# A change to a kernel

A Trainium2 kernel in raw Bass for eight cores. Each change is traced through the code before it is run; then its result is given, and at the end why.

## The inputs

From the reference program:

~~~python
kernel_name = 'mk_decoder_preln_d2_seqx_r8_c76c82'
~~~

The reference program's inputs, by name, type and shape, before any split over the cores:

~~~text
x: float32 [4, 256, 256]
ctx_512: float32 [4, 1601, 64]
L0_attn_W_qkvz: float32 [256, 12288]
L0_attn_W_ba: float32 [256, 64]
L0_attn_conv_w: float32 [8192, 4]
L0_attn_dt_bias: float32 [32]
L0_attn_A_log: float32 [32]
L0_attn_norm_weight: float32 [128]
L0_attn_W_out: float32 [4096, 256]
L0_xattn_Wq: float32 [2048, 256]
L0_xattn_w_kc_q: float32 [16, 128, 192]
L0_xattn_w_kc_kv: float32 [16, 128, 64]
L0_xattn_W_qr: float32 [16, 192, 64]
L0_xattn_W_kr: float32 [16, 64, 64]
L0_xattn_Wo: float32 [256, 2048]
L0_ffn_w_gate: float32 [1024, 256]
L0_ffn_w_up: float32 [1024, 256]
L0_ffn_w_down: float32 [256, 1024]
L1_attn_Wq: float32 [256, 256]
L1_attn_Wk: float32 [64, 256]
L1_attn_Wv: float32 [64, 256]
L1_attn_Wp: float32 [256, 256]
L1_xattn_Wq: float32 [256, 256]
L1_xattn_Wkv_expand: float32 [512, 64]
L1_xattn_Wout: float32 [256, 256]
L1_ffn_gate_weight: float32 [64, 256]
L1_ffn_w_gate: float32 [64, 256, 96]
L1_ffn_w_up: float32 [64, 256, 96]
L1_ffn_w_down: float32 [64, 96, 256]
~~~

## The kernel

This version passes the check below. Parts that the changes do not touch are left out, as marked.

~~~python
from contextlib import ExitStack
import concourse.bass as bass
import concourse.mybir as mybir
F32, BF16 = mybir.dt.float32, mybir.dt.bfloat16
ALU = mybir.AluOpType
ACT = mybir.ActivationFunctionType
AX_X = mybir.AxisListType.X
P = 128
CORES = 8
B, SEQ, D = 4, 256, 256
KD = D // P
C = SEQ // P
OWN = C - 1
HALVES = CORES // B
BANK = 512
NEG = -3.0e38
class Shared:
    def __init__(self, nc, ctx):
        self.nc, self.ctx = nc, ctx
        self.x = self.sb("x", [P, C, D])
        self.xnT = self.sb("xnT", [P, KD, SEQ])
        self.ident = self.sb("ident", [P, 4, P])
        self.neghalf = self.sb("neghalf", [P, 16])
        self.sems = []
        self.bank = ctx.enter_context(nc.psum_tensor("bank", [P, 8, BANK], F32))
    def sb(self, name, shape):
        return self.ctx.enter_context(self.nc.sbuf_tensor(name, shape, F32))
    def sem(self, name):
        self.sems.append(self.nc.alloc_semaphore(name=name))
        return self.sems[-1]
    def end_layer(self):
        self.nc.clear_and_free_semaphores(self.sems)
        self.nc.all_engine_barrier()
        self.sems = []
def start(nc, m, x, ident4, fetch, fetch_small):
    s_load = m.sem("st_load")
    with nc.Block() as block:
        @block.sync
# ... lines 39 to 49 stand in the diff
def layer_norm(nc, m, tag, tiles, fetch=None):
    s_stat, s_mv, s_eps, s_rstd, s_xn, s_tr, s_copied = (
        m.sem(f"{tag}_{n}") for n in ("stat", "mv", "eps", "rstd", "xn", "tr", "copied"))
    n, t0 = len(tiles), tiles[0]
    with ExitStack() as tmp:
        def sb(name, shape):
            return tmp.enter_context(nc.sbuf_tensor(f"{tag}_{name}", shape, F32))
        stat, mv = sb("stats", [P, C, 6]), sb("meanvar", [P, C, 2])
        vare, rstd = sb("vare", [P, C]), sb("rstdv", [P, C])
        xn = sb("xnorm", [P, C, D])
        with nc.Block() as block:
            if fetch is not None:
                @block.sync
                def _(sp):
                    fetch(sp)
            @block.vector
            def _(dve):
                for t in tiles:
                    nc.vector.bn_stats(stat[:, t, :], m.x[:, t, :]).then_inc(s_stat, 1)
                for j, t in enumerate(tiles):
                    dve.wait_ge(s_stat, j + 1)
                    nc.vector.bn_aggr(mv[:, t, :], stat[:, t, :]).then_inc(s_mv, 1)
                dve.wait_ge(s_mv, n)
                nc.vector.tensor_scalar(vare[:, t0:t0 + n], mv[:, t0:t0 + n, 1], 1e-5, None, ALU.add).then_inc(s_eps, 1)
                dve.wait_ge(s_rstd, 1)
                for t in tiles:
# ... lines 76 to 98 left out
HK, GR, HW = 16, 2, P
HV = HK * GR
TAPS = 4
J = 4
ROUNDS = HK // J
NT = J * C
QKV = (2 + GR) * HW
ZW = GR * HW
POOL = {"w": KD * J * QKV, "raw": (2 + GR) * J * (TAPS - 1 + SEQ), "ct0": (2 + GR) * J * SEQ, "z0": NT * GR * HW,
        "wz": KD * J * ZW}
class Pool:
    def __init__(self, m):
        self.t = m.sb("pool", [P, sum(POOL.values())])
    def part(self, name):
        names = list(POOL)
        at = sum(POOL[n] for n in names[:names.index(name)])
        return self.t[:, at:at + POOL[name]]
class DeltaGates:
    ROWS = ROUNDS * GR * C * J
    def __init__(self, nc, m, ctx, d, gates):
        self.nc, self.m, self.d, self.gates = nc, m, d, gates
        self.s = {n: m.sem(f"dg_{n}") for n in (
            "in ba t beta abs rl ex u den ln e0 num dd rd n2 lp sp ea g al cum eg out lay turned p0 r1 p1 r2").split()}
        def sb(name, shape, dt=F32):
            return ctx.enter_context(nc.sbuf_tensor(f"dg_{name}", shape, dt))
        self.w = sb("w", [P, KD, 2 * HV])
        self.dt, self.alog, self.ea = sb("dt", [P, HV]), sb("alog", [P, HV]), sb("ea", [P, HV])
        self.upper = sb("upper", [P, P])
        (self.t, self.beta, self.ab, self.rl, self.ex, self.u, self.den, self.ln, self.e0, self.sp, self.g, self.al,
         self.eg) = (sb(n, [P, C, HV]) for n in "t beta ab rl ex u den ln e0 sp g al eg".split())
        self.lay = sb("lay", [P, ROUNDS, C, GR, J])
        self.parts = sb("parts", [self.ROWS, 3, P], BF16)
        self.rest = sb("rest", [self.ROWS, 2, P])
# ... lines 132 to 143 stand in the diff
        for n in range(C):
            for k in range(KD):
                last = nc.tensor.matmul(m.bank[:, 0, 2 * HV * n:2 * HV * n + 2 * HV], m.xnT[:, k, P * n:P * n + P],
                                        self.w[:, k, :], start=(k == 0), stop=(k == KD - 1))
        last.then_inc(self.s["ba"], 1)
    def tensor_sums(self, pe):
        pe.wait_ge(self.s["g"], 1)
        self.nc.tensor.matmul(self.m.bank[:, 7, 0:C * HV], self.upper[:], self.g[:].rearrange("p t h -> p (t h)"),
                              start=True, stop=True).then_inc(self.s["cum"], 1)
    def tensor_rows(self, pe):
        pe.wait_ge(self.s["lay"], C + 1)
        self.nc.tensor.transpose(self.turned, self.lay[:].rearrange("p e c r j -> p (e c r j)"),
                                 self.m.ident[:, 0, :]).then_inc(self.s["turned"], 1)
    def vector(self, dve):
        v, s = self.nc.vector, self.s
        t, ab, ex, u, den, e0, ln = self.t, self.ab, self.ex, self.u, self.den, self.e0, self.ln
        dve.wait_ge(s["in"], 64)
        dve.wait_ge(s["beta"], 1)
        v.tensor_tensor(t[:], self.ba[:, :, 1, :], self.dt[:].unsqueeze(1).to_broadcast([P, C, HV]), ALU.add).then_inc(s["t"], 1)
        dve.wait_ge(s["t"], 1)
        v.scalar_tensor_tensor(out=ab[:], in0=t[:], scalar=-1.0, in1=t[:], op0=ALU.mult, op1=ALU.max).then_inc(s["abs"], 1)
        v.tensor_scalar(self.rl[:], t[:], 0.0, None, ALU.max).then_inc(s["rl"], 1)
        dve.wait_ge(s["ex"], 1)
        v.tensor_scalar(u[:], ex[:], 1.0, None, ALU.add).then_inc(s["u"], 1)
        dve.wait_ge(s["u"], 1)
        v.tensor_scalar(den[:], u[:], 1.0, None, ALU.subtract).then_inc(s["den"], 1)
# ... lines 170 to 184 left out
        v.tensor_tensor(self.sp[:], ln[:], self.rl[:], ALU.add).then_inc(s["sp"], 1)
# ... lines 186 to 200 left out
        for q, a in enumerate((self.beta, self.eg)):
            for c in range(C):
                v.tensor_copy(self.gates[:, :, q, c::C, :],
                              a[:, c, :].rearrange("p (e j r) -> p e j r", j=J, r=GR)).then_inc(s["out"], 1)
    def scalar(self, act):
        a, s = self.nc.scalar, self.s
        act.wait_ge(s["ba"], 1)
        a.activation(self.beta[:], self.ba[:, :, 0, :], ACT.Sigmoid).then_inc(s["beta"], 1)
        act.wait_ge(s["in"], 64)
        a.activation(self.ea[:], self.alog[:], ACT.Exp).then_inc(s["ea"], 1)
        act.wait_ge(s["abs"], 1)
        a.activation(self.ex[:], self.ab[:], ACT.Exp, scale=-1.0).then_inc(s["ex"], 1)
        act.wait_ge(s["u"], 1)
        a.activation(self.ln[:], self.u[:], ACT.Ln).then_inc(s["ln"], 1)
        act.wait_ge(s["g"], 1)
        a.activation(self.al[:], self.g[:], ACT.Exp, scale=-1.0).then_inc(s["al"], 1)
        act.wait_ge(s["cum"], 1)
        a.activation(self.eg[:], self.cum, ACT.Exp, scale=-1.0).then_inc(s["eg"], 1)
        act.wait_ge(s["turned"], 1)
        a.activation(self.parts[:, 0], self.turned, ACT.Copy).then_inc(s["p0"], 1)
class Count:
    def __init__(self, sem, names):
        self.sem, self.n = sem, len(names)
        self.index = {name: k for k, name in enumerate(names)}
        assert len(self.index) == self.n
    def credit(self):
        return 2 * self.n
    def after(self, e, name):
# ... lines 229 to 248 stand in the diff
    PR = GR * J // 2
    BLOCKS = [(r, t) for r in range(2) for t in range(2)]
    CH = range(2 + GR)
    NCH = len(CH)
    FRONT = [("kk", c) for c in range(C)] + [("qk", c) for c in range(C)] + [("k",)]
    def two(*name):
        return [name + (c, bank) for c in range(C) for bank in range(2)]
    PJ = [("p", ch, hf) for ch in CH for hf in range(2)]
    FRONT += [("v", g) for g in range(4)] + [("n", c) for c in range(C)] + PJ[:2] + [("pad", 0)] + PJ[2:4]
    FILL = dict(zip(range(1, TOP), PJ[4:] + [("z", 0)]))
    LEVEL_JOBS = two("y", 0)
    for l in range(1, TOP):
        LEVEL_JOBS += two("t1", l) + two("x", l) + [FILL[l], ("pad", l)] + two("y", l)
    LEVEL_JOBS += [("t1", TOP, c) for c in range(C)] + two("x", TOP)
    TAIL = [(n, h) for n in ("u0", "s", "o0", "ks", "qs") for h in range(GR)] + [("z", 1), ("u1", 0), ("u1", 1), ("z", 2)]
    TAIL += [("o1", 0), ("o1", 1), ("sr",)] + [("xt", 0, h) for h in range(GR)] + [("z", 3), ("ss",), ("out", 0), ("out", 1)]
    TAIL += [("a", g) for g in range(2)]
    TAIL += [("xt", 1, h) for h in range(GR)] + [("a", g) for g in range(2, 4)] + [("out", 2), ("out", 3)]
    ZJ = [("z", q) for q in range(4)]
    SUMS = [("sr",), ("ss",)] + [("a", g) for g in range(4)]
    PROJ = PJ + ZJ + SUMS
    RING = FRONT + LEVEL_JOBS + TAIL
    RING += [("pad", TOP + n) for n in range(-len(RING) % 8)]
    assert len(RING) % 8 == 0
    FOLD_A = dict(enumerate([PJ[0], PJ[2]] + [FILL[l] for l in range(1, TOP)] + [("z", 1)]))
    FOLD_B = dict(enumerate([PJ[3]] + [("pad", l) for l in range(1, TOP)] + [("z", 2), ("sr",), ("z", 3)], 1))
    assert list(FOLD_A) == list(range(fold.PAIRS)) and list(FOLD_B) == list(range(1, fold.STEPS))
    FOLD_READ = {job: (fold.read_a, i + 1) for i, job in FOLD_A.items()}
    FOLD_READ.update((job, (fold.read_b, i)) for i, job in FOLD_B.items())
    EARLY = 2
    V_PROJ = [("conv", ch, i, j) for ch in CH for i in range(1, TAPS) for j in range(J)]
    A_PROJ = [("raw", ch, hf) for ch in CH for hf in range(2)]
# ... lines 281 to 283 left out
    V = [n for c in range(C) for n in [("n", h, c) for h in range(GR)] + [("w0", c)]]
    V += [("a", h, c) for c in range(C) for h in range(GR)]
    V += [("x0", c) for c in range(C)] + [("kd", h) for h in range(GR)] + [("v", g) for g in range(4)]
    V_AHEAD = ["ss"] + [("e", g) for g in range(4)]
    for l in range(1, TOP):
        V += [("t1", l, c) for c in range(C)] + [("x", l, c) for c in range(C)]
    V += [("t1", TOP, c) for c in range(C)] + ["yd"]
    V += [("u0", h) for h in range(GR)] + [("o0", h) for h in range(GR)] + [("ks", h) for h in range(GR)]
    V += [("qs", h) for h in range(GR)] + [(n, 0, h) for h in range(GR) for n in ("r2", "ms")]
    V += [("u1", h) for h in range(GR)] + [("o1", h) for h in range(GR)]
    V += [(n, 1, h) for h in range(GR) for n in ("r2", "ms")] + [("x+", q) for q in range(4)]
    A = [("y", l, c) for l in range(TOP) for c in range(C)]
    A.insert(A.index(("y", 4, 0)), "zs")
    A += ["yd"]
    A += [("y", TOP, c) for c in range(C)] + [("s", h) for h in range(GR)]
    A += [(n, c, h) for c in range(C) for n in ("sq", "xt") for h in range(GR)]
    G_AHEAD = ["r", "nk", "rq", "r2", "c2"] + [("ec", g) for g in range(4)]
    G = ["xi"] + [("r", h) for h in range(GR)]
    G += [(n, 0, h) for h in range(GR) for n in ("rp", "xn")]
    G += [("xg", h) for h in range(GR)] + [(n, 1, h) for h in range(GR) for n in ("rp", "xn")]
    MAT = [j for j in RING if j not in PROJ and j[0] != "pad"]
    pj, vj, aj = (Count(m.sem(f"dn_proj_{n}"), s) for n, s in (("pe", PJ + ZJ), ("dve", V_PROJ), ("act", A_PROJ)))
    qj = Count(m.sem("dn_sums_pe"), SUMS)
    pm, vm, am, gm = (Count(m.sem(f"dn_mat_{n}"), s) for n, s in (("pe", MAT), ("dve", V), ("act", A), ("pool", G)))
    zj = Count(m.sem("dn_gate_act"), ZJ)
    gh = Count(m.sem("dn_ahead_act"), AHEAD)
# ... lines 310 to 317 stand in the diff
        if n == "k":
            return vm, ("kd", 1)
        if n in ("kk", "qk"):
            return vm, ("n" if n == "kk" else "a", GR - 1, job[1])
        if n == "n":
            return vm, ("x0", job[1])
        if n in ("t1", "x") and job[1] < TOP:
            return vm, job[:3]
        if job[:2] == ("y", TOP - 1):
            return (am if job[2] == 0 else vm), "yd"
        if n == "y":
            return am, job[:3]
        if job[:2] == ("x", TOP):
            return am, ("y", TOP, job[2])
        if n in ("s", "xt"):
            return am, job
        if n == "out":
            return vm, ("x+", job[1])
        return vm, job
    FIRST = dict(zip(PJ + ZJ, [1, 2, 3, 4, 5, 6, 7, 0, 1, 2, 3, 4]))
    def bank_of(job):
        return RING.index(job) % 8
    def bank_in(e, job):
        return FIRST[job] if first(e) else bank_of(job)
    fold.bank_a = {i: bank_of(job) for i, job in FOLD_A.items()}
    fold.bank_b = {i: bank_of(job) for i, job in FOLD_B.items()}
    def rounds(eng, front, project, rest, gates_ahead):
        project(0, 0)
        gates_ahead(0, 0)
        for e in range(ROUNDS):
            front(e, e % 2)
            if not last_round(e):
                project(e + 1, 1 - e % 2)
            rest(e, e % 2)
    def first(e):
        return e == 0
    def last_round(e):
        return e == ROUNDS - 1
# ... lines 356 to 369 stand in the diff
        ct = [pool.part("ct0").rearrange("p (c j t) -> p c j t", c=NCH, j=J), sb("ct1", [P, NCH, J, SEQ])]
        z = [pool.part("z0").rearrange("p (t r n) -> p t r n", t=NT, r=GR), sb("z1", [P, NT, GR, HW])]
        xg = sb("xg", [P, GR, NT, HW])
        ssv, rr, = sb("ssv", [P, 2, NT]), sb("rr", [P, 2, NT])
        nk, rq, r2 = sb("nk", [P, NT]), sb("rq", [P, NT]), sb("r2", [P, NT])
        c2 = sb("c2", [P, NT, GR])
        E = sb("E", [P, 4, 4, P])
        sq = raw[:, 0:2, :, TAPS - 1:]
        Ec = sb("Ec", [P, 4, 4, P])
        sqx = Ec
        halves = Ec[:].rearrange("p g j n -> p (g j n)").rearrange("p (b c r m n) -> p b c r m n", b=2, c=C, r=2, m=PR)
        T1, Y = halves[:, 0], halves[:, 1]
        MT = sb("MT", [P, 4, 4, P])
        xn = MT
        AT = sb("AT", [P, 4, 4, P])
        xT = sb("xT", [P, 4, 4, P])
        flat = xT[:].rearrange("p g j n -> p (g j n)")
        X = flat[:, 0:1024].rearrange("p (c m t n) -> p c m t n", c=C, m=PR, t=2)
        T6 = flat[:, 1024:1536].rearrange("p (c m n) -> p c m n", c=C, m=PR)
        Yf = sb("Y", [P, C, PR, 2, P])
        vp = sb("vp", [P, GR, NT, HW])
        kd = sb("kd", [P, GR, J, HW])
        U = sb("U", [P, GR, J, HW])
        S = sb("S", [HW, GR, J, HW])
        R = sb("R", [P, GR, J, HW])
        srow = R[:, 0].rearrange("p j n -> p (j n)")
        ks = sb("ks", [P, GR, J, HW])
        os_ = ks
        qs = sb("qs", [P, GR, J, HW])
        ssx, rx = sb("ssx", [P, GR, C, J]), sb("rx", [P, GR, C, J])
        def four(bank):
            return m.bank[:, bank, :].rearrange("p (j n) -> p j n", j=J)
        def cols(a):
            return a.unsqueeze(2).to_broadcast([P, 4, P])
        N64 = P // 2
        def half(n):
            return slice(N64 * n, N64 * n + N64)
        def pair(bank):
            return m.bank[:, bank:bank + 2, 0:PR * N64].rearrange("p b (m n) -> p b m n", m=PR)
        def full(c, h, j):
            return Yf[:, c, (J * h + j) // 2, j % 2, :]
# ... lines 411 to 422 stand in the diff
                        sp.wait_ge(pj.sem, pj.after(e - 1, ZJ[-1]))
                        sp.dma_start(wz, d["dn_wz"][e]).then_inc(s_wz, 16)
                    sp.wait_ge(qj.sem, qj.after(e - 1, ("a", 3)))
                    for n in range(3):
                        sp.dma_start(rows[n:n + 1, :], first_gates.parts[4 * J * e:4 * J * e + 4 * J, n, :]).then_inc(s_rows, 16)
                    if not last_round(e):
                        sp.wait_ge(pj.sem, pj.after(e, PJ[-1]))
                        sp.dma_start(w, d["dn_w"][e + 1]).then_inc(s_w, 16)
                    else:
                        sp.wait_ge(pj.sem, pj.after(e, PJ[-1]))
                        for i in range(2):
                            fold.load(sp, i)
                        sp.wait_ge(vj.sem, vj.after(e, LAST_CONV))
                        sp.wait_ge(qj.sem, qj.after(e, ("sr",)))
                        for i in range(2, fold.SLOTS):
                            fold.load(sp, i)
                    sp.wait_ge(pm.sem, pm.after(e - 1, ("out", 3)))
                    sp.dma_start(wo[:], d["dn_wo"][e]).then_inc(s_wo, 16)
                for i in range(fold.SLOTS, fold.PAIRS):
                    sp.wait_ge(fold.s_b, i - 2)
                    fold.load(sp, i)
            @block.tensor
            def _(pe):
                pe.sem_inc(pj.sem, pj.credit())
                pe.sem_inc(qj.sem, qj.credit())
                pe.sem_inc(pm.sem, pm.credit())
                first_gates.tensor_logits(pe)
                def take(job, e, now):
                    n = RING.index(job)
                    if first(e) and job in PROJ:
# ... lines 453 to 456 left out
                    while (RING[k] not in FOLD_READ if last_round(r) and RING[k] in PROJ else
                           RING[k][0] == "pad" and not (last_round(r) and RING[k] in FOLD_READ)):
# ... lines 459 to 478 left out
                def gate_job(e, s, job):
                    if first(e):
# ... lines 481 to 484 left out
                    pe.wait_ge(s_wz, e * 16 + 16)
                    bank = take(job, e, e - 1)
                    for c in range(C):
                        for k in range(KD):
                            last = nc.tensor.matmul(m.bank[:, bank, ZW * c:ZW * c + ZW],
                                                    m.xnT[:, k, P * c:P * c + P], wz[:, k, job[1], :],
                                                    start=(k == 0), stop=(k == KD - 1))
                    last.then_inc(pj.sem, 1)
                def gates_ahead(e, s):
# ... lines 494 to 496 left out
                    pe.wait_ge(s_pad, 3)
                    sum_rows(e)
                    sum_columns(e)
                    for g in range(4):
                        decay_rows(e, g)
                def decay_rows(e, g):
                    bank = take(("a", g), e, e - 1)
                    if first(e):
                        for had in [n for n in SUMS[:2 + g] if bank_of(n) == bank]:
                            if had == ("sr",):
                                pe.wait_ge(gh.sem, gh.after(0, had))
                            else:
                                pe.wait_ge(vh.sem, vh.after(0, "ss" if had == ("ss",) else ("e", had[1])))
                    pe.wait_ge(s_rows, 48 * (e + 1))
                    nc.tensor.matmul(m.bank[:, bank, :], ones3[:], rows[:, J * P * g:J * P * g + J * P],
                                     start=True, stop=True).then_inc(qj.sem, 1)
                def sum_rows(e):
                    bank = take(("sr",), e, e - 1)
                    pe.wait_ge(gh.sem, gh.after(e, ("sq", 1)))
                    for i in range(4):
                        last = nc.tensor.matmul(m.bank[32 * i:32 * i + 32, bank, :], ones[:],
                                                sq[:, i // 2, 2 * (i % 2):2 * (i % 2) + 2, :], start=True, stop=True)
                    last.then_inc(qj.sem, 1)
                def sum_columns(e):
                    bank = take(("ss",), e, e - 1)
                    pe.wait_ge(gh.sem, gh.after(e, ("sr",)))
                    for i in range(4):
# ... lines 524 to 533 stand in the diff
                            for had in [p for p in PJ[:n] if FIRST[p] == bank]:
                                pe.wait_ge(aj.sem, aj.after(0, ("raw",) + had[1:]))
                            if bank == 7:
                                pe.wait_ge(first_gates.s["eg"], 1)
                            if bank == 0:
                                pe.wait_ge(first_gates.s["r1"], 1)
                        _, ch, hf = job
                        for a in range(2):
                            for k in range(KD):
                                last = nc.tensor.matmul(m.bank[:, bank, SEQ * a:SEQ * a + SEQ],
                                                        w[:, k, 2 * hf + a, HW * ch:HW * ch + HW], m.xnT[:, k, :],
                                                        start=(k == 0), stop=(k == KD - 1))
                        last.then_inc(pj.sem, 1)
                def front(e, s):
                    q, k = ct[s][:, 0], ct[s][:, 1]
                    pe.wait_ge(sj.sem, sj.after(e, ("silu", 1)))
                    for c in range(C):
                        bank = take(("kk", c), e, e)
                        for j in range(J):
                            last = nc.tensor.matmul(m.bank[:, bank, P * j:P * j + P], k[:, j, P * c:P * c + P],
                                                    k[:, j, P * c:P * c + P], start=True, stop=True)
                        last.then_inc(pm.sem, 1)
                    for c in range(C):
                        bank = take(("qk", c), e, e)
                        for j in range(J):
                            last = nc.tensor.matmul(m.bank[:, bank, P * j:P * j + P], k[:, j, P * c:P * c + P],
# ... lines 560 to 572 left out
                    for c in range(C):
                        bank = take(("n", c), e, e)
                        pe.wait_ge(vm.sem, vm.after(e, ("w0", c)))
                        nc.tensor.matmul(m.bank[:, bank, 0:2 * PR * 32], swap[:], w0[:, c].rearrange("p m n -> p (m n)"),
# ... lines 577 to 582 left out
                def folded(i):
                    e = ROUNDS - 1
                    if i in FOLD_A:
                        fold.first_products(pe, i, take(FOLD_A[i], e, e))
                    if i in FOLD_B:
                        fold.second_products(pe, i, take(FOLD_B[i], e, e))
                def rest(e, s):
# ... lines 590 to 706 left out
                    pe.wait_ge(s_wo, e * 16 + 16)
# ... lines 708 to 733 left out
                rounds(pe, front, lambda e, s: project(e, PJ if first(e) else []), rest, gates_ahead)
            @block.scalar
            def _(act):
# ... lines 737 to 742 left out
                act.wait_ge(s_pad, 1)
                first_gates.scalar(act)
# ... lines 745 to 757 left out
                def silu(e, s, ch):
                    act.wait_ge(vj.sem, vj.after(e, ("conv", ch, TAPS - 1, J - 1)))
# ... lines 760 to 767 left out
                def raw_copy(e, ch, hf):
                    act.wait_ge(vj.sem, vj.after(e - 1, ("conv", ch, TAPS - 1, J - 1)))
                    act.wait_ge(pj.sem, pj.after(e, ("p", ch, hf)))
                    nc.scalar.activation(raw[:, ch, 2 * hf:2 * hf + 2, TAPS - 1:],
                                         m.bank[:, bank_in(e, ("p", ch, hf)), :].rearrange("p (j t) -> p j t", j=2),
                                         ACT.Copy).then_inc(aj.sem, 1)
                def first_tap(e, s, ch):
                    if ch == 0:
                        act.wait_ge(s_cw[s], (e - s) * 8 + 16)
                        act.wait_ge(pm.sem, pm.after(e - 2, ("qs", GR - 1)))
                    act.wait_ge(aj.sem, aj.after(e, ("raw", ch, 1)))
                    for j in range(J):
                        last = nc.scalar.activation(ct[s][:, ch, j], raw[:, ch, j, 0:SEQ], ACT.Copy,
                                                    scale=cw[s][:, j, ch, 0:1])
                    last.then_inc(tj.sem, 1)
                def project(e, s):
                    for ch in CH if first(e) else CH[:EARLY]:
# ... lines 785 to 789 left out
                def rest(e, s):
# ... lines 791 to 796 left out
                    act.wait_ge(s_pad, 4)
# ... lines 798 to 805 left out
                    if not more:
                        act.wait_ge(pj.sem, pj.after(e, ZJ[-1]))
                        for i in range(2):
                            fold.copy_first(act, i)
                    for l in range(TOP):
                        if not more and l:
                            fold.copy_first(act, l + 1)
# ... lines 813 to 817 left out
                        for c in range(C):
                            src = pair_of(("y", l, c))
                            if l < TOP - 1:
                                nc.scalar.activation(Y[:, c], src, ACT.Copy).then_inc(am.sem, 1)
                            else:
                                nc.scalar.activation(Y[:, c, 1], src[:, 1], ACT.Copy).then_inc(am.sem, 1)
# ... lines 824 to 833 left out
                    src = pair_of(("y", TOP - 1, 0))
                    for r, t in BLOCKS:
                        last = nc.scalar.activation(Yf[half(r), 0, :, t, half(r)], src[half(t), r], ACT.Copy)
                    last.then_inc(am.sem, 1)
                    for c in range(C):
                        src = pair_of(("x", TOP, c))
                        nc.scalar.activation(Yf[half(0), c, :, :, half(1)].rearrange("p m t n -> p t m n"), src[half(0)],
# ... lines 841 to 855 left out
                    def turned(c):
                        for h in range(GR):
                            nc.scalar.activation(xT[:, 2 * h + c], bank(("xt", c, h)), ACT.Copy,
                                                 scale=nw[:, 0:1]).then_inc(am.sem, 1)
# ... lines 860 to 863 left out
                    else:
                        fold.copy_first(act, TOP + 1)
# ... lines 866 to 877 left out
            def _(pool):
                t = nc.gpsimd
                t.memset(raw[:, :, :, 0:TAPS - 1], 0.0).then_inc(s_pad, 1)
                t.memset(ones[:], 1.0).then_inc(s_pad, 1)
                pool.wait_ge(s_pad, 2)
                t.memset(ones3[:], 1.0).then_inc(s_pad, 1)
                pool.wait_ge(s_pad, 3)
                t.memset(Yf[half(1), :, :, :, half(0)], 0.0).then_inc(s_pad, 1)
                pool.wait_ge(s_pad, 4)
                pool.sem_inc(gm.sem, gm.credit())
                pool.sem_inc(ph.sem, ph.credit())
                pool.wait_ge(s_cst, 48)
                def scaled_decays(e):
                    beta = gates[:, e, 0]
# ... lines 892 to 896 left out
                    t.tensor_scalar(rq[:], rr[:, 0], float(HW) ** -0.5, None, ALU.mult).then_inc(ph.sem, 1)
# ... lines 898 to 908 left out
                    x = X.rearrange("p c m t n -> p (c m t) n")
                    t.tensor_copy(x, eye.unsqueeze(1).to_broadcast([P, 2 * C * PR, N64])).then_inc(gm.sem, 1)
                def rest(e, s):
                    for h in range(GR):
                        pool.wait_ge(vm.sem, vm.after(e, ("ks", h)))
                        t.tensor_tensor(R[:, h], vp[:, h, 1::C, :], ks[:, h], ALU.subtract).then_inc(gm.sem, 1)
                    def rms(c, h):
                        pool.wait_ge(vm.sem, vm.after(e, ("ms", c, h)))
                        t.tensor_tensor(rx[:, h, c], ssx[:, h, c], m.neghalf[:, 0:4], ALU.pow).then_inc(gm.sem, 1)
                        pool.wait_ge(gm.sem, gm.after(e, ("rp", c, h)))
                        t.tensor_tensor(xn[:, 2 * h + c], xg[:, h, c::C, :], cols(rx[:, h, c]), ALU.mult).then_inc(gm.sem, 1)
                    for h in range(GR):
                        rms(0, h)
                    for h in range(GR):
                        pool.wait_ge(vm.sem, vm.after(e, ("o1", h)))
                        pool.wait_ge(am.sem, am.after(e, "zs"))
                        t.tensor_tensor(xg[:, h, 1::C, :], os_[:, h], z[s][:, 1::C, h, :], ALU.mult).then_inc(gm.sem, 1)
                    for h in range(GR):
                        rms(1, h)
                    if not last_round(e):
                        scaled_decays(e + 1)
                rounds(pool, front, lambda e, s: None, rest, lambda e, s: scaled_decays(e))
            @block.vector
            def _(dve):
                t = nc.vector
# ... lines 934 to 940 stand in the diff
                    if i == 1:
                        dve.wait_ge(tj.sem, tj.after(e, ("tap", ch)))
                    for j in heads:
                        if i > 1:
                            dve.wait_ge(vj.sem, vj.after(e, ("conv", ch, i - 1, j)))
                        t.scalar_tensor_tensor(out=ct[s][:, ch, j], in0=raw[:, ch, j, i:i + SEQ],
                                               scalar=cw[s][:, j, ch, i:i + 1], in1=ct[s][:, ch, j],
                                               op0=ALU.mult, op1=ALU.add).then_inc(vj.sem, 1)
                def half_taps(e, s, numbers):
                    for n in numbers:
                        tap(e, s, n // 6, 1 + n % 6 // 2, (2 * (n % 2), 2 * (n % 2) + 1))
                def project(e, s):
                    dve.wait_ge(s_cw[s], (e - s) * 8 + 16)
                    if first(e):
                        half_taps(e, s, range(24))
                def source(e, name):
# ... lines 957 to 962 stand in the diff
                        src = bank(("kk", c))
                        for h in range(GR):
                            dve.wait_ge(ph.sem, ph.after(e, ("ec", SG.index((h, c)))))
                            t.tensor_tensor(MT[:, GR * c + h], src, Ec[:, 2 * h + c], ALU.mult).then_inc(vm.sem, 1)
                        dve.wait_ge(vm.sem, vm.after(e, ("n", GR - 1, c)))
                        for r in range(2):
                            last = t.tensor_tensor(w0[half(r), c], MT[half(r), GR * c:GR * c + GR].rearrange("p g j n -> p (g j) n")
                                                   [:, :, N64 * r + 1:N64 * r + N64:2],
                                                   masks[half(r), 0, 0:32].unsqueeze(1).to_broadcast([N64, 2 * PR, 32]),
                                                   ALU.mult)
                        last.then_inc(vm.sem, 1)
                    for c in range(C):
                        triangle(c)
                    for c in range(C):
                        src = bank(("qk", c))
                        for h in range(GR):
                            t.tensor_tensor(AT[:, 2 * h + c], src, E[:, 2 * h + c], ALU.mult).then_inc(vm.sem, 1)
                    dve.wait_ge(gm.sem, gm.after(e, "xi"))
                    for c in range(C):
                        dve.wait_ge(pm.sem, pm.after(e, ("n", c)))
                        x = X[:, c].rearrange("p m t n -> p (m t) n")[:, :, 0::2]
                        src = m.bank[:, bank_of(("n", c)), 0:2 * PR * 32].rearrange("p (m n) -> p m n", n=32)
                        t.tensor_tensor(x, x, src, ALU.subtract).then_inc(vm.sem, 1)
                    src = bank(("k",))
                    for h in range(GR):
                        t.tensor_tensor(kd[:, h], src, E[:, 2 * h, :, P - 1:P].to_broadcast([P, 4, P]),
# ... lines 989 to 997 left out
                def decays(e, numbers):
                    dve.wait_ge(ph.sem, ph.after(e - 1, ("ec", 3)))
                    for g in numbers:
                        h, c = SG[g]
                        dve.wait_ge(qj.sem, qj.after(e, ("a", g)))
                        src = m.bank[:, bank_of(("a", g)), :]
                        t.tensor_tensor_scan(E[:, 2 * h + c].rearrange("p j n -> p (j n)"), src,
# ... lines 1005 to 1009 left out
                def rest(e, s):
                    eg = gates[:, e, 1]
                    def bank(name):
                        return source(e, name)
                    def ahead(*numbers, folded=()):
                        if not last_round(e):
                            half_taps(e + 1, 1 - s, numbers)
                        else:
                            for i in folded:
                                fold.copy_second(dve, i)
                    if last_round(e):
                        dve.wait_ge(pm.sem, pm.after(e - 1, ("qs", GR - 1)))
                        fold.copy_second(dve, 1)
# ... lines 1023 to 1025 left out
                    for l in range(1, TOP):
                        for c in range(C):
                            t.tensor_tensor(T1[:, c], pair_of(("t1", l, c)),
                                            masks[:, l, :].unsqueeze(1).unsqueeze(1).to_broadcast([P, 2, PR, N64]),
# ... lines 1030 to 1041 left out
                    src = pair_of(("y", TOP - 1, 1))
                    for r, b in BLOCKS:
                        last = t.tensor_copy(Yf[half(r), 1, :, b, half(r)], src[half(b), r])
# ... lines 1045 to 1057 left out
                    def mean_square(c, h):
                        t.tensor_reduce(ssx[:, h, c], sqx[:, 2 * h + c], AX_X, ALU.add).then_inc(vm.sem, 1)
                        dve.wait_ge(vm.sem, vm.after(e, ("r2", c, h)))
                        t.tensor_scalar(ssx[:, h, c], ssx[:, h, c], 1.0 / HW, 1e-6, ALU.mult, ALU.add).then_inc(vm.sem, 1)
# ... lines 1062 to 1085 left out
L, LR, CQ, KW = 64, 64, 192, P
# ... lines 1087 to 1090 left out
class LatentFold:
    PAIRS, STEPS, SLOTS = PAIRS, PAIRS + 2, 4
    def __init__(self, nc, m, d, pool):
        self.nc, self.m, self.d = nc, m, d
        self.wfold = pool.part("ct0").rearrange("p (i k h a n) -> p i k h a n", i=PAIRS, k=KD, h=2, a=2)
        self.wouts = pool.part("wz").rearrange("p (i n) -> p i n", i=PAIRS)
# ... lines 1097 to 1104 left out
        self.s_w = [m.sem(f"fold_w{n}") for n in range(self.SLOTS)]
# ... lines 1106 to 1111 left out
    def load(self, eng, i):
        n = i % self.SLOTS
        eng.dma_start(self.low[n][self.rows(i)], self.d["mla_low"][i]).then_inc(self.s_w[n], 16)
        eng.dma_start(self.tall[n], self.d["mla_tall"][i]).then_inc(self.s_w[n], 16)
    def first_products(self, pe, i, bank):
        nc, m = self.nc, self.m
        pe.wait_ge(self.s_w[i % self.SLOTS], i // self.SLOTS * 32 + 32)
# ... lines 1119 to 1156 left out
    def copy_second(self, dve, i):
# ... lines 1158 to 1162 left out
        if i >= 2:
            src = bank[:, n, 2 * L:2 * L + KD * 2 * L].rearrange("p (k h n) -> p k h n", k=KD, h=2)
            for a in range(2):
                last = t.tensor_copy(self.wfold[:, i - 2, :, :, a, :], src)
        last.then_inc(self.read_b, 1)
def latent_attention(nc, m, tag, d, pool, fold, fetch_later):
# ... lines 1169 to 1187 left out
    with ExitStack() as tmp:
        def sb(name, shape, dt=F32):
            return tmp.enter_context(nc.sbuf_tensor(f"mla_{name}", shape, dt))
# ... lines 1191 to 1193 left out
        wfold, wouts = fold.wfold, fold.wouts
# ... lines 1195 to 1199 left out
        def fetch(sp):
            for dst, src in ((key, "ctxT"), (cosT, "cosT"), (sw, "swT"), (sinT, "sinT")):
                for rows, at in halves:
                    sp.dma_start(dst[rows], d["mla_" + src][:, at:at + HALF]).then_inc(s_kin, 16)
        layer_norm(nc, m, tag, range(C), fetch)
# ... lines 1205 to 1257 left out
        assert 2 * LT * PER * P <= sum(POOL.values()) - POOL["wz"]
# ... lines 1259 to 1397 left out
class MlpWeights:
# ... lines 1399 to 1403 left out
    def load(self, eng):
        for dst, src in ((self.gate, "f0_gate"), (self.up, "f0_up"), (self.down, "f0_down")):
            eng.dma_start(dst[:], self.d[src]).then_inc(self.loaded, 16)
# ... lines 1407 to 1459 left out
G, GH, HD = 4, 4, 16
WIDE_HD = 32
class AttentionWeights:
    def __init__(self, nc, ctx, tag, d, names):
        self.names = {n: d[f"{tag}_{n}"] for n in names.split()}
        self.held = {n: ctx.enter_context(nc.sbuf_tensor(f"{tag}_{n}", list(src.shape), F32))
                     for n, src in self.names.items()}
        self.loaded = nc.alloc_semaphore(name=f"{tag}_loaded")
    def load(self, eng):
        for n, src in self.names.items():
            eng.dma_start(self.held[n][:], src).then_inc(self.loaded, 16)
# ... lines 1471 to 1495 left out
def causal_attention(nc, m, norm, tag, weights, mask, mask_loaded, context, keys_of):
# ... lines 1497 to 1507 left out
    with ExitStack() as tmp:
        def sb(name, shape):
            return tmp.enter_context(nc.sbuf_tensor(f"{tag}_{name}", shape, F32))
# ... lines 1511 to 1523 left out
        def score(g):
            first = GH if g == 1 else 0
            at = SEQ if g == 3 else 0
            return m.bank[:, first:first + GH, at:at + SEQ]
# ... lines 1528 to 1696 left out
EXPERTS, TOP, EW = 64, 8, 96
# ... lines 1698 to 1728 left out
def experts(nc, m, norm, w, out, s_out):
    s_gu, s_sg, s_wg, s_h, s_ht, s_htc, s_y, s_x = (
        m.sem(f"moe_{n}") for n in ("gu", "sg", "wg", "h", "ht", "htc", "y", "x"))
    s_lg, s_cp, s_mx, s_rep, s_sel, s_sub, s_exp, s_em, s_sum, s_rec, s_w = (
        m.sem(f"rt_{n}") for n in ("lg", "cp", "mx", "rep", "sel", "sub", "exp", "em", "sum", "rec", "w"))
    layer_norm(nc, m, norm, [OWN])
    with ExitStack() as tmp:
        def sb(name, shape):
            return tmp.enter_context(nc.sbuf_tensor(f"moe_{name}", shape, F32))
# ... lines 1738 to 1746 left out
        with nc.Block() as block:
# ... lines 1748 to 1810 left out
            def _(pool):
                pool.wait_ge(s_w, 1)
# ... lines 1813 to 1820 left out
            def _(dve):
# ... lines 1822 to 1838 left out
                nc.vector.tensor_scalar(weight[:], em[:], rec[:], None, ALU.mult).then_inc(s_w, 1)
# ... lines 1840 to 1847 left out
def program(nc, d, out):
    with ExitStack() as ctx:
# ... lines 1850 to 1852 left out
        fold = LatentFold(nc, m, d, pool)
        delta_attention(nc, m, "ln1", d, pool, fold)
        m.end_layer()
        with ExitStack() as late:
# ... lines 1857 to 1869 left out
            latent_attention(nc, m, "ln2", d, pool, fold, fetch_later)
# ... lines 1871 to 1883 left out
def kernel(**inputs):
# ... lines 1885 to 1889 left out
    arrays = {"ident4": np.tile(np.eye(P, dtype=np.float32), (1, 4))}
# ... lines 1891 to 1898 left out
    def heads32(w, swap):
        w = w.reshape(G, GH, HD, -1)
        if swap:
# ... lines 1902 to 1934 left out
    w = inputs["L0_attn_W_qkvz"].reshape(KD, P, ROUNDS, J, QKV + ZW).transpose(2, 1, 0, 3, 4)
    arrays["dn_w"], arrays["dn_wz"] = w[..., :QKV], w[..., QKV:]
    wba = inputs["L0_attn_W_ba"].reshape(D, HK, 2, GR).transpose(0, 2, 1, 3).reshape(D, 2 * HV)
    arrays["dn_wba"] = tiles(wba)
    arrays["dn_dt"], arrays["dn_alog"] = inputs["L0_attn_dt_bias"], inputs["L0_attn_A_log"]
    cw = inputs["L0_attn_conv_w"].reshape(-1, HW, TAPS)
    cw = np.concatenate([cw[:HK, None], cw[HK:2 * HK, None], cw[2 * HK:].reshape(HK, GR, HW, TAPS)], 1)
    arrays["dn_cw"] = cw.reshape(ROUNDS, J, 2 + GR, HW, TAPS).transpose(0, 3, 1, 2, 4)
    arrays["dn_wo"] = inputs["L0_attn_W_out"].reshape(ROUNDS, J, GR, HW, D).transpose(0, 3, 1, 2, 4)
    arrays["dn_nw"] = inputs["L0_attn_norm_weight"].reshape(HW, 1)
    arrays["dn_upper"] = np.triu(np.ones((P, P), np.float32))
    row, col = np.arange(P)[:, None], np.arange(P)[None, :]
    row, col = row % (P // 2), col[:, :P // 2]
    masks = [((row >> l) != (col >> l)) & ((row >> (l + 1)) == (col >> (l + 1))) & (row > col) for l in range(6)]
    masks[0] = (row % 2 == 0) & (row // 2 == col)
    arrays["dn_masks"] = np.stack(masks + [row == col], 1).astype(np.float32)
# ... lines 1951 to 1978 left out
~~~

## The check

Each version is built for the chip and then run in the instruction-level simulator with its race detector on. The run must end, and the outputs must be finite and agree with the reference within bounds. A version can fail by a data race, a semaphore race, a deadlock, NaN or inf, wrong values, a read of memory that it has not written, or a refusal by the build. The simulator fills memory that was never written with NaN and refuses most reads of bytes that still belong to an earlier tile. The race detector takes semaphore waits and drains, with what follows from them, as order. Queue order serves between TensorE's matmuls and transposes, except in the row-tile case below; on another engine it does not order a compute instruction's write after an earlier compute instruction's read, whatever the distance. It also counts as data races, when nothing orders them, two engines on one PSUM bank and 32-partition quadrant, reads included; two matmuls from different row tiles of one tiling mode into one bank and quadrant; and two Pool instructions in which different Q7 cores both read or both write the same 16 partitions, the cores being counted from each operand's start partition. A wait on an engine's compute instruction covers its earlier compute instructions. Most reads of SBUF or PSUM bytes last written under another tensor's name are refused, padding included.

## Change 1, to the kernel above

~~~diff
--- before.py
+++ after.py
@@ -39,11 +39,11 @@
         def _(sp):
             sp.dma_start(m.x[:], x.rearrange("(c p) d -> p c d", p=P)).then_inc(s_load, 16)
             fetch(sp)
-            sp.wait_ge(s_load, 32)
         @block.scalar
         def _(act):
             act.dma_start(m.ident[:], ident4.rearrange("p (n q) -> p n q", n=4)).then_inc(s_load, 16)
             fetch_small(act)
+            act.wait_ge(s_load, 32)
         @block.vector
         def _(dve):
             nc.vector.memset(m.neghalf[:], -0.5)
@@ -132,12 +132,14 @@
         self.ba = m.bank[:, 0, 0:C * 2 * HV].rearrange("p (t q h) -> p t q h", t=C, q=2)
         self.cum = m.bank[:, 7, 0:C * HV].rearrange("p (t h) -> p t h", t=C)
         self.turned = m.bank[0:self.ROWS, 0, 0:P]
-    def fetch(self, sp):
+    def fetch_logits(self, sp):
         s_in, d = self.s["in"], self.d
         sp.dma_start(self.w[:], d["dn_wba"]).then_inc(s_in, 16)
         sp.dma_start(self.dt[:], d["dn_dt"].partition_broadcast(P)).then_inc(s_in, 16)
-        sp.dma_start(self.alog[:], d["dn_alog"].partition_broadcast(P)).then_inc(s_in, 16)
-        sp.dma_start(self.upper[:], d["dn_upper"]).then_inc(s_in, 16)
+    def fetch_sums(self, act):
+        s_in, d = self.s["in"], self.d
+        act.dma_start(self.upper[:], d["dn_upper"]).then_inc(s_in, 16)
+        act.dma_start(self.alog[:], d["dn_alog"].partition_broadcast(P)).then_inc(s_in, 16)
     def tensor_logits(self, pe):
         nc, m = self.nc, self.m
         pe.wait_ge(self.s["in"], 64)
@@ -229,20 +231,29 @@
         return e * self.n + self.index[name] + 1 + 2 * self.n
 def delta_attention(nc, m, norm, d, pool, fold):
     s_w, s_wz = m.sem("dn_w"), m.sem("dn_wz")
+    s_cst, s_cw = m.sem("dn_cst"), [m.sem(f"dn_cw{s}") for s in range(2)]
     with ExitStack() as tmp:
         def sb(name, shape):
             return tmp.enter_context(nc.sbuf_tensor(f"dn_{name}", shape, F32))
+        nw, masks, swap = sb("nw", [HW, 1]), sb("masks", [P, 7, P // 2]), sb("swap", [P, P])
+        cw = [sb(f"cw{s}", [P, J, 2 + GR, TAPS]) for s in range(2)]
         gates = sb("gates", [P, ROUNDS, 2, NT, GR])
         w = pool.part("w").rearrange("p (k j n) -> p k j n", k=KD, j=J)
         wz = pool.part("wz").rearrange("p (k j n) -> p k j n", k=KD, j=J)
         first_gates = DeltaGates(nc, m, tmp, d, gates)
-        start(nc, m, d["x"], d["ident4"], lambda sp: sp.dma_start(w, d["dn_w"][0]).then_inc(s_w, 16),
-              first_gates.fetch)
+        def fetch_weights(sp):
+            first_gates.fetch_logits(sp)
+            sp.dma_start(w[:, :, :, 0:2 * HW], d["dn_w"][0, :, :, :, 0:2 * HW]).then_inc(s_w, 16)
+            sp.dma_start(cw[0][:], d["dn_cw"][0]).then_inc(s_cw[0], 16)
+            sp.dma_start(w[:, :, :, 2 * HW:QKV], d["dn_w"][0, :, :, :, 2 * HW:QKV]).then_inc(s_w, 16)
+        start(nc, m, d["x"], d["ident4"], fetch_weights, first_gates.fetch_sums)
         def fetch(sp):
+            for dst, src in ((masks, "masks"), (swap, "swap"), (nw, "nw")):
+                sp.dma_start(dst[:], d["dn_" + src]).then_inc(s_cst, 16)
             sp.dma_start(wz, d["dn_wz"][0]).then_inc(s_wz, 16)
         layer_norm(nc, m, norm, range(C), fetch)
-        delta_rounds(nc, m, d, gates, first_gates, w, wz, s_w, s_wz, pool, fold)
-def delta_rounds(nc, m, d, gates, first_gates, w, wz, s_w, s_wz, pool, fold):
+        delta_rounds(nc, m, d, gates, first_gates, w, wz, cw, (nw, masks, swap), s_w, s_wz, s_cw, s_cst, pool, fold)
+def delta_rounds(nc, m, d, gates, first_gates, w, wz, cw, constants, s_w, s_wz, s_cw, s_cst, pool, fold):
     GS = [(h, c) for h in range(GR) for c in range(C)]
     SG = [(h, c) for c in range(C) for h in range(GR)]
     TOP = 6
@@ -310,8 +321,8 @@
     vh, ph = Count(m.sem("dn_ahead_dve"), V_AHEAD), Count(m.sem("dn_ahead_pool"), G_AHEAD)
     sj, tj = Count(m.sem("dn_silu_act"), SILU), Count(m.sem("dn_tap_act"), TAP)
     s_rows = m.sem("dn_rows_loaded")
-    s_cst, s_pad = (m.sem(f"dn_{n}") for n in ("cst", "pad"))
-    s_cw, s_wo = [m.sem(f"dn_cw{s}") for s in range(2)], m.sem("dn_wo")
+    s_pad, s_wo = m.sem("dn_pad"), m.sem("dn_wo")
+    nw, masks, swap = constants
     LAST_CONV = V_PROJ[-1]
     def reader(job):
         n = job[0]
@@ -356,14 +367,10 @@
     with ExitStack() as tmp:
         def sb(name, shape):
             return tmp.enter_context(nc.sbuf_tensor(f"dn_{name}", shape, F32))
-        cw = [sb(f"cw{s}", [P, J, NCH, TAPS]) for s in range(2)]
         wo = sb("wo", [HW, J, GR, D])
-        nw = sb("nw", [HW, 1])
         ones = sb("ones", [P, 32])
         rows = tmp.enter_context(nc.sbuf_tensor("dn_rows", [3, 4 * J * P], BF16))
         ones3 = tmp.enter_context(nc.sbuf_tensor("dn_ones3", [3, P], BF16))
-        masks = sb("masks", [P, TOP + 1, P // 2])
-        swap = sb("swap", [P, P])
         w0 = sb("w0", [P, C, PR * 2, P // 4])
         eye = masks[:, TOP, :]
         raw = pool.part("raw").rearrange("p (c j t) -> p c j t", c=NCH, j=J)
@@ -411,12 +418,11 @@
         with nc.Block() as block:
             @block.sync
             def _(sp):
-                for dst, src in ((masks, "masks"), (nw, "nw"), (swap, "swap")):
-                    sp.dma_start(dst[:], d["dn_" + src]).then_inc(s_cst, 16)
                 for e in range(ROUNDS):
                     s = e % 2
-                    sp.wait_ge(vj.sem, vj.after(e - 2, LAST_CONV))
-                    sp.dma_start(cw[s][:], d["dn_cw"][e]).then_inc(s_cw[s], 16)
+                    if not first(e):
+                        sp.wait_ge(vj.sem, vj.after(e - 2, LAST_CONV))
+                        sp.dma_start(cw[s][:], d["dn_cw"][e]).then_inc(s_cw[s], 16)
                     if first(e):
                         sp.wait_ge(first_gates.s["r2"], 1)
                     else:
@@ -524,10 +530,12 @@
                         last = nc.tensor.transpose(m.bank[:, bank, P * i:P * i + P], srow[:, P * i:P * i + P], m.ident[:, 0, :])
                     last.then_inc(qj.sem, 1)
                 def project(e, jobs):
-                    pe.wait_ge(s_w, e * 16 + 16)
+                    if not first(e):
+                        pe.wait_ge(s_w, e * 16 + 32)
                     for n, job in ((PJ.index(p), p) for p in jobs):
                         bank = take(job, e, e - 1)
                         if first(e):
+                            pe.wait_ge(s_w, 16 if job[1] < 2 else 32)
                             if n == 3:
                                 first_gates.tensor_sums(pe)
                                 first_gates.tensor_rows(pe)
@@ -934,7 +942,6 @@
                 dve.sem_inc(vj.sem, vj.credit())
                 dve.sem_inc(vm.sem, vm.credit())
                 dve.sem_inc(vh.sem, vh.credit())
-                dve.wait_ge(s_cst, 48)
                 dve.wait_ge(s_pad, 1)
                 first_gates.vector(dve)
                 def tap(e, s, ch, i, heads):
@@ -957,6 +964,8 @@
                     dve.wait_ge(pm.sem, pm.after(e, name))
                     return four(bank_of(name))
                 def front(e, s):
+                    if first(e):
+                        dve.wait_ge(s_cst, 48)
                     def bank(name):
                         return source(e, name)
                     def triangle(c):
~~~

### Trace

1. The hunks, in order.
- `start`: the wait `s_load >= 32` moves from SP to ACT. It touches m.x and m.ident.
- `DeltaGates`: `fetch` splits into `fetch_logits` (SP: dg_w, dg_dt) and `fetch_sums` (ACT: dg_upper, dg_alog), all on `s["in"]`.
- `delta_attention`: nw, masks, swap and cw are allocated here, and `s_cst` and `s_cw` are created here. Round 0's `dn_w` becomes two DMAs on `s_w`, with cw[0] between them. The constants load in the layer norm's `fetch`.
- `delta_rounds`: takes those as arguments and drops its own copies. SP's constant loads go, and cw is loaded only for e > 0.
- PE `project`: the wait becomes `e * 16 + 32` for later rounds, and 16 or 32 per job in round 0.
- DVE: `s_cst >= 48` moves from the block's head into the first `front`.

2. `s_load`. Two DMAs add 16 each, one on SP and one on ACT; 32 is the full sum, so `act.wait_ge(s_load, 32)` covers both whichever lands first. The wait still sits inside the same `nc.Block()`, only on another engine. Can DVE's `bn_stats` on m.x overtake it? As before, that depends on the close of the block joining the engines, which one engine's wait held up in the old version too. The role is unchanged; only the engine differs.

3. `s["in"]`. Four DMAs give 4 × 16 = 64, now from two queues. The readers `tensor_logits`, `vector` and `scalar` all wait for 64, the total, so no partial sum can satisfy them. `upper` is read in `tensor_sums` behind `s["g"]`, which follows DVE's wait for 64. The dg_w, dt, alog and upper buffers each have one writer. This closes.

4. Allocation. The moved tensors keep their sizes: cw is 2 × 4·4·4·4 = 512 bytes per partition, masks 7·64·4 = 1792, swap 512, nw 4. They are now alive through `layer_norm`, whose largest temporary is xnorm at 2 KiB and which is freed before `delta_rounds` allocates. The rounds' own total is unchanged. Shapes agree: NCH = 2 + GR = 4 and TOP + 1 = 7.

5. The split of `dn_w`. QKV = 4·128 = 512 and 2·HW = 256. The first DMA writes columns 0:256, the second 256:512, for KD = 2 and J = 4. Source and destination are both [128, 2, 4, 256], with a contiguous last dim of 1 KiB. Channel ch reads `HW * ch:HW * ch + HW`, so ch 0 and 1 lie in the first half and ch 2 and 3 in the second. Jobs are `("p", ch, hf)`, so `job[1] < 2` selects the right half. The column arithmetic is right.

6. `s_w` in later rounds. Round 0 totals 32. The load of `dn_w[1]` during e = 0 makes 48, and PE at e = 1 waits 1·16 + 32 = 48. At e = 3 it waits 80 = 32 + 3·16. The later loads are issued after `pj.after(e, PJ[-1])`, by which point PE has already required 32. These counts hold.

7. `s_w` in round 0. The issuing code is:
`sp.dma_start(w[:, :, :, 0:2 * HW], ...).then_inc(s_w, 16)`, then cw[0] on its own semaphore, then `sp.dma_start(w[:, :, :, 2 * HW:QKV], ...).then_inc(s_w, 16)`.
SP waits on nothing between them. The reader's first job ("p",0,0) does `pe.wait_ge(s_w, 16)`. Is the 16 bound to the first half? Both DMAs can be in flight together, and each contributes 16 unit increments from engines that finish independently. The Trainium skill's DMA page says completion is not FIFO per issuing engine, and that two DMAs in flight on one semaphore can pass a threshold of 16 before the first has landed, because the second's early completions fill the count. Eight from one and eight from the other make 16.

8. Could something else order the second DMA after the wait, or complete both before it? `start` waits only on `s_load`, a different semaphore. The layer norm's printed `fetch` only issues loads. `tensor_logits` waits on `s["in"]`, again another semaphore, and the two of its DMAs that SP issues come before both halves of `dn_w`, so they say nothing about `s_w`. The long time spent in the layer norm makes both halves likely to have landed, but likelihood in time is not a semaphore order. Nothing printed closes this: the wait at 16 can be met by different increments, and the matmul's read of w columns 0:128 is then also not proved to follow the first DMA. The passing code avoids this shape elsewhere: `fold.s_w` is one semaphore per slot with a full 32, and `s_cw` is one per parity.

9. `s_cw`. For s = 0 the early load gives 16, and e = 0 waits (0−0)·8 + 16 = 16. The e = 2 load is issued only after `vj.after(0, LAST_CONV)`, and the wait there is 2·8 + 16 = 32. For s = 1, e = 1 waits 16 and e = 3 waits 32. Each has at most one DMA outstanding, so this closes, in contrast with step 7.

10. `s_cst`. Three loads give 48, and every printed wait asks for 48. With DVE's wait moved, which DVE reads of masks come before `front`? `first_gates.vector` and the taps use none in the printed lines; the tail of `decays`, which `gates_ahead` runs before `front`, is left out. In `front`, the masks product for w0 follows the new wait. PE's use of swap waits on `vm.after(e, ("w0", c))`, a DVE instruction behind that wait. Pool keeps its own `s_cst >= 48` before eye. ACT's nw is read late in `turned`, far down the chain of products that passes through DVE.

11. Semaphore clearing. All the moved semaphores come from `m.sem` and are cleared in `end_layer`. `s_w` is fully awaited by then in every round.

12. Weighing. Space, shapes, cw, constants and input waits hold on the printed lines. The one fault is step 7's `16 if job[1] < 2` on a semaphore with two unordered DMAs. It exists on every schedule as a lack of order. The detector should meet it at PE's first projection as a wait that different increments can satisfy; the data race on w is the same fault seen from the bytes. Values would probably be right in the simulator's own timing, so the forecast is a semaphore race, with a data race second.

Verdict before the run: it fails with a semaphore race (chance of passing: 12 in 100).

### Result

The version failed with a semaphore race.

~~~text
SemaphoreRace: PE (I-216) waits for semaphore $109 dn_w >= 16, which can be met by SP (I-55) (incremented it to 16) and also by SP (I-57) (incremented it to 32): on hardware the wait may pass after either.
~~~

## Trying a fix

Step 7 found this fault. The message's `dn_w >= 16` is PE's wait for channels 0 and 1; SP's I-55 and I-57 are likely the two half loads. Each half needs its own semaphore, so that each wait counts one DMA in full.

~~~diff
--- before.py
+++ after.py
@@ -231,5 +231,5 @@
         return e * self.n + self.index[name] + 1 + 2 * self.n
 def delta_attention(nc, m, norm, d, pool, fold):
-    s_w, s_wz = m.sem("dn_w"), m.sem("dn_wz")
+    s_w, s_wv, s_wz = m.sem("dn_w"), m.sem("dn_wv"), m.sem("dn_wz")
     s_cst, s_cw = m.sem("dn_cst"), [m.sem(f"dn_cw{s}") for s in range(2)]
     with ExitStack() as tmp:
@@ -246,5 +246,5 @@
             sp.dma_start(w[:, :, :, 0:2 * HW], d["dn_w"][0, :, :, :, 0:2 * HW]).then_inc(s_w, 16)
             sp.dma_start(cw[0][:], d["dn_cw"][0]).then_inc(s_cw[0], 16)
-            sp.dma_start(w[:, :, :, 2 * HW:QKV], d["dn_w"][0, :, :, :, 2 * HW:QKV]).then_inc(s_w, 16)
+            sp.dma_start(w[:, :, :, 2 * HW:QKV], d["dn_w"][0, :, :, :, 2 * HW:QKV]).then_inc(s_wv, 16)
         start(nc, m, d["x"], d["ident4"], fetch_weights, first_gates.fetch_sums)
         def fetch(sp):
@@ -253,6 +253,6 @@
             sp.dma_start(wz, d["dn_wz"][0]).then_inc(s_wz, 16)
         layer_norm(nc, m, norm, range(C), fetch)
-        delta_rounds(nc, m, d, gates, first_gates, w, wz, cw, (nw, masks, swap), s_w, s_wz, s_cw, s_cst, pool, fold)
-def delta_rounds(nc, m, d, gates, first_gates, w, wz, cw, constants, s_w, s_wz, s_cw, s_cst, pool, fold):
+        delta_rounds(nc, m, d, gates, first_gates, w, wz, cw, (nw, masks, swap), s_w, s_wv, s_wz, s_cw, s_cst, pool, fold)
+def delta_rounds(nc, m, d, gates, first_gates, w, wz, cw, constants, s_w, s_wv, s_wz, s_cw, s_cst, pool, fold):
     GS = [(h, c) for h in range(GR) for c in range(C)]
     SG = [(h, c) for c in range(C) for h in range(GR)]
@@ -531,10 +531,10 @@
                     last.then_inc(qj.sem, 1)
                 def project(e, jobs):
-                    if not first(e):
-                        pe.wait_ge(s_w, e * 16 + 32)
+                    pe.wait_ge(s_w, e * 16 + 16)
                     for n, job in ((PJ.index(p), p) for p in jobs):
                         bank = take(job, e, e - 1)
                         if first(e):
-                            pe.wait_ge(s_w, 16 if job[1] < 2 else 32)
+                            if job[1] >= 2:
+                                pe.wait_ge(s_wv, 16)
                             if n == 3:
                                 first_gates.tensor_sums(pe)
~~~

In round 0 `s_w` has one DMA and `s_wv` the other, so each wait for 16 is a full count. The load for round 1 follows the last projection, which has required both, and brings `s_w` to 32, the count that `e * 16 + 16` asks for. One more semaphore is allocated; no SBUF is added. The main risk is a second fault hidden by the first, such as an early reader of the constants in a left-out line; the printed counts all close. Chance of passing: 88 in 100.

The patched version passed the check.

The run confirms that the race on `s_w` is gone and that no fault hid behind it in the simulator; the patched version was not run on a chip. The patch cures the fault: `s_w` and `s_wv` each have one DMA outstanding in round 0. It costs one semaphore and keeps the split, so projections of channels 0 and 1 still need not wait for the second half.

## Why change 1 failed

The rule is on the Trainium skill's DMA page: completion is not FIFO per issuing engine, and a semaphore shared by two DMAs in flight can pass a threshold before the first has landed. Before the change one DMA loaded all of `dn_w[0]`, so the wait for 16 asked for its full sum.

On a chip, matmuls could read weight columns not yet landed. The long layer norm makes that unlikely, but nothing orders it; not run.

The trace in hindsight. The forecast was right. Step 7 decided it, and step 8 looked for another order and found none printed. Recounted: 48 at e = 1 and 80 at e = 3 for the failing version, 32 and 64 for the patched version, 64 for `s["in"]`, 48 for `s_cst`. Step 10 rested partly on left-out lines for DVE's reads before `front`. Step 2 rested on the block's close joining the engines, which is not printed. The patched version keeps both moves and passed the check. The result also settles the order in step 12: the semaphore race was reported, not the data race on `w`.

To carry over. When one load is split into several DMAs on one semaphore, check every wait below the new total: unless the later DMA is ordered after that wait, or after the increments that the wait counts, such a threshold names none of them, even on one queue.
